# A change to a kernel

A Trainium2 kernel in raw Bass. Each change is traced through the code before it is run; then its result is given, and at the end why.

## The inputs

The reference program's inputs, by name, type and shape:

~~~text
L0_attn_x: float32 [1, 1024, 256]
L0_attn_W_cq: float32 [256, 192]
L0_attn_q_norm_w: float32 [192]
L0_attn_q_norm_b: float32 [192]
L0_attn_W_q: float32 [192, 3072]
L0_attn_W_ckv: float32 [256, 3072]
L0_attn_kv_norm_w: float32 [128]
L0_attn_kv_norm_b: float32 [128]
L0_attn_W_kv: float32 [128, 256]
L0_attn_W_o: float32 [2048, 256]
L0_attn_W_ip: float32 [256, 1024]
L0_attn_W_ig: float32 [256, 8]
L0_attn_W_sq: float32 [128, 128]
L0_attn_W_sk: float32 [128, 128]
L0_attn_W_sv: float32 [128, 128]
L0_attn_W_io: float32 [128, 256]
L0_ffn_W_up: float32 [1024, 256]
L0_ffn_W_gate: float32 [1024, 256]
L0_ffn_W_down: float32 [256, 1024]
~~~

## The kernel

This version passes the check below. Parts that the changes do not touch are left out, as marked.

~~~python
import concourse.bass as bass
from concourse import mybir
from contextlib import ExitStack
F32 = mybir.dt.float32
F32R = mybir.dt.float32r
BF16 = mybir.dt.bfloat16
U32 = mybir.dt.uint32
ALU = mybir.AluOpType
ACT = mybir.ActivationFunctionType
AX = mybir.AxisListType
S = 1024
D = 256
NH = 16
NP = NH // 2
NOPE = 128
# ... lines 16 to 21 left out
T = S // 128
K = D // 128
QLT = QL - 128
SCALE = float(HD) ** -0.5
SCALE_SIDE = float(128) ** -0.5
EPS = 1e-5
LOW, HIGH = -3.0e38, 3.0e38
# ... lines 29 to 40 left out
def attention_and_mlp(nc, x, xT, vec, W_cqg, W_qT, W_qpe, W_qps, W_ckv, kv_norm_w, W_kv, W_kvT, W_o,
                      W_ip, W_sq, W_sk, W_sv, W_io, W_upT, W_gateT, W_downT,
                      c_ident, c_cs, c_tok, c_blk, c_off, c_mean, out):
    top = ExitStack()
    with top:
        stack = [top]
        def sb(name, shape, dt=F32):
            return stack[-1].enter_context(nc.sbuf_tensor(name, shape, dt))
        def sem(name):
            return top.enter_context(nc.semaphore(name))
        SC = [top.enter_context(nc.psum_tensor(f"SC{i}", [128, 1024], F32)) for i in range(2)]
        J = [top.enter_context(nc.psum_tensor(f"J{i}", [128, 512], F32)) for i in range(NB)]
        acc = sb("acc", [128, T, D])
# ... lines 54 to 61 left out
        KK = [sb("KK0", [128, 2, S], F32R)]
# ... lines 63 to 84 left out
        vecs = sb("vecs", [128, 6])
# ... lines 86 to 104 left out
        KX, QX = sb("KX", [128, 2, S]), sb("QX", [128, 2, S])
# ... lines 106 to 119 left out
        KD, KL = [X[:, 0, :] for X in KK], [X[:, 1, :] for X in KK]
# ... lines 121 to 184 left out
        rk0_mul = [sem(f"rk0_mul{c}") for c in range(2)]
        rk0_ready = [sem(f"rk0_ready{c}") for c in range(2)]
# ... lines 187 to 198 left out
        hi = {k: sem(f"{k}_hi") for k in ("xs", "kt", "ab", "qn", "vs", "pv", "tc", "ht", "h2",
                                        "qm")}
        done = {k: sem(f"{k}_done") for k in
                ("xs", "qc", "qm", "kv", "kpe", "qp", "qps", "kt", "ab", "qn", "vs", "pv", "wo", "side", "tc",
                 "wb", "rw", "wtot", "ht", "h2")}
# ... lines 204 to 216 left out
        qm_scaled, kt_scaled = [sem(f"qm_scaled{c}") for c in range(4)], sem("kt_scaled")
# ... lines 218 to 229 left out
        rs_ready = sem("rs_ready")
        tp_ready, pt_lo = ready["tc"], done["tc"]
        io_hi, io_ready = sem("io_hi"), sem("io_ready")
        row_added = sem("row_added")
        side_dve = sem("side_dve")
        side_exp = sem("side_exp")
        PER = {"xs": 4, "qc": T, "qm": 4, "kv": 4, "kpe": 2, "qp": 2, "qps": 2, "kt": 2, "ab": 1, "qn": 2,
               "vs": 1, "pv": 4, "wo": 4, "side": 13, "tc": NCH, "wb": 1, "rw": 1, "wtot": 3, "ht": 2}
        def count(kind, unit, c):
            if kind == "rw":
                return unit - 1
            return PER[kind] * unit + c + 1
        PAIR_KINDS = ("io", "kv", "kpe", "qp", "kvn", "kvn2", "ropek", "ropeq", "wkv", "wqp")
        def unit(kind, off, p):
            if kind in ("wtot", "ht"):
                return off
            return p + off if kind in PAIR_KINDS else 2 * p + off
# ... lines 247 to 264 stand in the diff
            more = not last
            slots = [[] for _ in range(T)]
            def add(i, cond, *steps):
                if cond:
                    slots[i].extend(steps)
            if first and b == 0:
                return FIRST_HEAD
            def mlp_steps():
                if b == 0:
                    add(0, True, ("wld", 0, 0), ("wld", 0, 1))
# ... lines 275 to 287 stand in the diff
            def late_steps():
                add(4, True, ("ln1", 0, 0))
                add(5, True, ("ln1n", 0, 0))
                add(6, True, ("ht", 0, 0), ("ln1", 0, 1))
                add(7, True, ("ug", 0, 0), ("ug", 0, 1), ("ln1n", 0, 1))
            add(0, tail, *t(m, 7), ("wo", m, 2))
            add(1, tail, ("pv", m, 3))
            add(1, True, *t(h, 0))
            if b == 0:
                add(0, True, ("kvn2", 0, 2))
                add(0, more, ("wkv", 1, 0))
                add(1, True, ("stk", n, 0), ("stq", n, 0), ("kvn2", 0, 3), ("vs", n, 0))
                add(2, True, *t(h, 1), ("wo", m, 3))
                add(2, True, ("kt", n, 0), ("kt", n, 1))
                add(3, more, ("kpe", 1, 0))
                add(3, True, ("pv", h, 0), *t(h, 2), ("ab", n, 0))
                add(4, more, ("kpe", 1, 1), ("ropek", 1, 0))
                add(4, True, *t(h, 3), ("wo", h, 0), ("rw", n, 0))
                add(4, last, ("io0", 0, 0))
                add(4, True, ("qn", n, 0))
                add(4, more, ("wosp", h + 2, 0), ("wqn", h + 2, 0), ("wqp", 1, 0))
                add(5, more, ("kv", 1, 0))
                add(5, True, ("pv", h, 1), *t(h, 4), ("qn", n, 1))
                add(6, more, ("kv", 1, 1))
                add(6, True, *t(h, 5), ("wo", h, 1))
                add(6, last, ("rw", 2, 0))
                add(6, more, ("kv", 1, 2))
                add(7, more, ("kv", 1, 3))
# ... lines 316 to 338 stand in the diff
                add(6, more and not first, ("io", 1, 0))
                add(6, True, *t(h, 5), ("wo", h, 1))
                add(6, more, ("rw", n, 0))
                add(7, more, ("wosp", h + 2, 0), ("wqn", h + 2, 0))
                add(7, True, ("pv", h, 2), *t(h, 6))
# ... lines 344 to 349 left out
            for i in range(T):
                e = min(exp_at[b][i], len(slots[i]))
                s += [("qk", h, i), *slots[i][:e], ("exp", h, i), *slots[i][e:]]
            return s
        def pair_steps(first=False, last=False):
            return head_steps(0, first, last) + head_steps(1, first, last)
# ... lines 356 to 370 stand in the diff
        def one(kind, n):
            return (kind, 0, n)
        def mlp_steps_of(n):
            a = [one("ug", n), one("m", n - 2)]
            q, e = divmod(n - LAG, ET)
# ... lines 376 to 381 left out
        EPILOGUE = [("wo", NH - 1, 2), *t(NH - 1, 7), one("ug", 2), one("ht", 1), one("m", 0), one("ug", 3), ("pv", NH - 1, 3),
                    one("m", 1), one("ln1", 2), one("ug", 4), one("m", 2), ("wo", NH - 1, 3), one("ln1n", 2), one("ug", 5),
# ... lines 384 to 388 left out
        BANKED = tuple(k for k in PER if k not in ("vs", "xs", "qc"))
        def banked(steps):
            return [s for s in steps if s[0] in BANKED or s[0] == "skip"]
        FIRST, MID, LAST = pair_steps(first=True), pair_steps(), pair_steps(last=True)
# ... lines 393 to 412 left out
        def half(c):
            return slice(512 * c, 512 * c + 512)
# ... lines 415 to 425 left out
        def _(sp):
            sp.dma_start(r_cq, W_cqg.rearrange("(k p) n -> p k n", p=128)).then_inc(ld_cq, 16)
            for c in (0, 2):
                sp.dma_start(KX[:, :, quarter(c)], xT.rearrange("(k p) n -> p k n", p=128)[:, :, quarter(c)]).then_inc(ld_xt[c], 16)
# ... lines 430 to 435 left out
            def stack(kind, u, p, b):
                r, other = slice(64 * b, 64 * b + 64), slice(64 * (1 - b), 64 * (1 - b) + 64)
                hold(sp, sc_ready, T * (u - 1))
                if kind == "stk":
                    sp.wait_ge(rk_ready, p + 1)
                    for rows in (r, other):
                        sp.dma_start(KK[b][rows, :, :].bitcast(F32), RK[r, :, :].bitcast(F32)).then_inc(stacked[b], 16)
# ... lines 443 to 446 left out
            def load(kind, u):
# ... lines 448 to 455 left out
                if kind == "wqn":
                    wait(sp, wqn_ready, u)
                    rows = W_qT[bass.ds(u * NOPE, NOPE), :]
                    sp.dma_start(r_qn[:, :, :].rearrange("p r n -> p (r n)"), rows).then_inc(ld_qn, 16)
# ... lines 460 to 463 left out
            def swap_first(X, evicted, c, swapped):
                sp.wait_ge(evicted, c + 1)
                for e in range(2):
                    sp.dma_start(X[e::2, 1, half(c)], X[1 - e::2, 0, half(c)]).then_inc(swapped[c], 16)
# ... lines 468 to 490 left out
            def run(steps, p):
                for kind, off, c in steps:
# ... lines 493 to 501 left out
                    if kind == "wld":
                        src = (W_upT, W_gateT, W_downT)[c].rearrange("(k p) n -> p k n", p=128)
                        if c == 2:
                            sp.wait_ge(ready["kt"], PER["kt"] * NH)
                            sp.wait_ge(done["vs"], NH + 1)
# ... lines 507 to 523 left out
        def rope(eng, X, hi_, lo_, swapped, mul, rdy, u):
# ... lines 525 to 536 left out
            eng.tensor_tensor(lo_[:, :], X[:, 0, :], hi_[:, :].bitcast(F32), ALU.subtract).then_inc(rdy, 1)
# ... lines 538 to 543 left out
        def rope_q_first(eng, c):
            q, (x0, x1) = half(c), roped_q(c)
            eng.wait_ge(ld_cs[c], 16)
            eng.wait_ge(ready["qp"], c + 1)
            eng.tensor_tensor(x0, J[bank_of[("qp", 0, c)]][:, :], cosT[:, q], ALU.mult).then_inc(done["qp"], 1)
            eng.wait_ge(ready["qps"], c + 1)
            eng.tensor_tensor(x1, J[bank_of[("qps", 0, c)]][:, :], sinT[:, q], ALU.mult).then_inc(done["qps"], 1)
            eng.wait_ge(done["qp"], c + 1)
            eng.wait_ge(done["qps"], c + 1)
# ... lines 553 to 556 left out
            eng.tensor_tensor(QS[0][64:128, q], x0[0:64, :], QS[0][0:64, q].bitcast(F32), ALU.subtract).then_inc(rq0_ready, 1)
        @blk1.gpsimd
        def _(gp):
# ... lines 560 to 571 left out
            gp.tensor_tensor(Wcql[:, :, :], r_cq, Wcqh[:, :, :].bitcast(F32), ALU.subtract).then_inc(cq_ready, 1)
            def split(loaded, n_loaded, raw, wh, wl, wh_done, wl_done, used, n_used, u):
# ... lines 574 to 577 left out
                gp.tensor_tensor(wl, raw, wh.bitcast(F32), ALU.subtract).then_inc(wl_done, 1)
# ... lines 579 to 583 left out
            def run(steps, p):
                for kind, off, c, bank in steps:
# ... lines 586 to 596 left out
                    if kind == "wqpl":
                        gp.wait_ge(wqp_hi, 1)
                        gp.tensor_tensor(Wqpl[:, :, :, :], r_qp[:, :, :, :], Wqph[:, :, :, :].bitcast(F32), ALU.subtract).then_inc(wqp_ready, 1)
                        gp.wait_ge(wqp_hi, 2)
                        gp.tensor_tensor(Wqsl, r_qps.rearrange("p (r n) -> p r n", r=2), Wqsh.bitcast(F32), ALU.subtract).then_inc(wqp_ready, 1)
# ... lines 602 to 607 left out
                    if kind == "vs":
# ... lines 609 to 612 left out
                        gp.tensor_copy(Vh[b][:, :, :], v).then_inc(hi["vs"], 1)
                        gp.wait_ge(hi["vs"], u + 2)
                        gp.tensor_tensor(Vl[b][:, :, :], v, Vh[b][:, :, :].bitcast(F32), ALU.subtract).then_inc(done["vs"], 1)
                    if kind == "vsh":
                        q = slice(4 * c, 4 * c + 4)
                        gp.wait_ge(kvn_done, c + 1)
                        gp.tensor_copy(Vh[0][:, q, :], kvraw[:, q, tile(0)]).then_inc(hi["vs"], 1)
                        gp.wait_ge(hi["vs"], c + 1)
                        gp.tensor_tensor(Vl[0][:, q, :], kvraw[:, q, tile(0)], Vh[0][:, q, :].bitcast(F32), ALU.subtract).then_inc(done["vs"], 1)
                    if kind == "tern":
# ... lines 623 to 626 left out
                        gp.tensor_scalar(low[c % 2], raw[w][:, half(j)], nthr[:, w:w + 1], None, ALU.is_lt).then_inc(low_done, 1)
                    if kind == "m":
                        gp.wait_ge(hh_done, c + 1)
                        gp.tensor_tensor(Hl[c % HB], hid[c % 4], Hh[c % HB].bitcast(F32), ALU.subtract).then_inc(hl_done, 1)
# ... lines 631 to 655 left out
                    if kind == "rks":
# ... lines 657 to 659 left out
                        gp.tensor_tensor(KX[:, 1, q], KX[:, 1, q], sinT[:, q], ALU.mult).then_inc(rk0_mul[c], 1)
                    if kind == "rkrows":
                        q = half(c)
                        gp.wait_ge(rk0_mul[c], 3)
                        gp.tensor_copy(RKh[:, q], KX[:, 0, q]).then_inc(head1_hi, 1)
                        gp.wait_ge(head1_hi, c + 3)
                        gp.tensor_tensor(RKl[:, q], KX[:, 0, q], RKh[:, q].bitcast(F32), ALU.subtract).then_inc(head1_lo, 1)
                        if c == 1:
                            for n in range(2):
                                gp.wait_ge(rk0_ready[n], 2)
                            gp.wait_ge(head1_lo, 4)
                            gp.sem_inc(rk_ready, 1)
                    if kind == "rqrows":
# ... lines 673 to 676 left out
                        gp.tensor_tensor(RQl[:, q], x0, RQh[:, q].bitcast(F32), ALU.subtract).then_inc(head1_lo, 1)
# ... lines 678 to 681 left out
                    if kind == "rkm":
                        X, q = KX, half(c)
                        gp.tensor_tensor(X[:, 0, q], X[:, 0, q], cosT[:, q], ALU.mult).then_inc(rk0_mul[c], 1)
                        gp.wait_ge(rk0_mul[c], 2)
                        gp.tensor_tensor(X[:, 0, q], X[:, 0, q], X[:, 1, q], ALU.add).then_inc(rk0_mul[c], 1)
# ... lines 687 to 704 left out
        def _(pe):
# ... lines 706 to 710 left out
            def qk(h, pair, b, i):
                first = isinstance(pair, int) and pair == 0 and b == 0
                if first and i % 4 == 0:
                    c = i // 4
                    pe.wait_ge(done["qn"], count("qn", h, c))
                    pe.wait_ge(done["kt"], count("kt", h, c))
                    pe.wait_ge(rk0_ready[c], 2)
                    pe.wait_ge(rq0_ready, c + 1)
                if i == 0 and not first:
                    pe.wait_ge(done["qn"], count("qn", h, 1))
                    pe.wait_ge(done["kt"], count("kt", h, 1))
# ... lines 722 to 740 left out
            def pv(h, b, g, o):
                if isinstance(h, int) and h == 0:
                    if g % 2 == 0:
                        pe.wait_ge(done["vs"], g // 2 + 1)
                elif g == 0:
                    pe.wait_ge(done["vs"], h + 2)
# ... lines 747 to 751 left out
            def side(c, o):
                w = done["side"]
                if c == 0 or c == 1:
                    pe.wait_ge(qc_norm[c], 2 - c)
                    for t in range(4):
                        last = pe.transpose(o[0:8, tile(t)], gts[:, 4 * c + t, :], ident[:, :])
                    return last
                if c == 2:
                    pe.wait_ge(side_dve, 4)
                    return mm(o[:, 0:64], lhsT=ones8, rhs=i8d[:, :], start=True, stop=True)
                if c in (3, 4):
                    pe.wait_ge(side_dve, 5)
                    pe.wait_ge(ld_x, 16)
                    for t in range(T):
                        last = mm(o[:, 0:64], lhsT=acc[:, t, tile(c - 3)], rhs=oneh[:, t, :], start=t == 0, stop=t == T - 1)
                    return last
                pe.wait_ge(w, c - 1 if c == 6 else c)
                if c in (5, 6):
                    if c == 5:
                        pe.wait_ge(ld_wip, 16)
                    for h in range(4):
                        q = 4 * (c - 5) + h
                        for k in range(K):
                            last = mm(o[:, 8 * h:8 * h + 8], lhsT=wip[:, k, tile(q)], rhs=selT[:, k, 8 * q:8 * q + 8],
                                      start=k == 0, stop=k == K - 1)
                    return last
                if c == 7:
                    pe.wait_ge(ld_ws, LD_WS)
                    mm(o[:, 0:64], lhsT=wside[:, 0, :], rhs=istT, start=True, stop=True)
                    return mm(o[:, 64:128], lhsT=wside[:, 1, :], rhs=istT, start=True, stop=True)
                if c == 8:
                    return mm(o[0:64, 0:128], lhsT=istT, rhs=wside[:, 2, :], start=True, stop=True)
                if c == 9:
                    return mm(o[0:64, 0:64], lhsT=sqT, rhs=skT, start=True, stop=True)
                if c == 10:
                    pe.wait_ge(side_dve, 9)
                    return mm(o[0:64, 0:8], lhsT=sp_s, rhs=mean8[:, :], start=True, stop=True)
                if c == 11:
                    return mm(o[:, 0:8], lhsT=svs, rhs=pms[:, :], start=True, stop=True)
                return mm(o[:, 0:8], lhsT=wside[:, 3, :], rhs=soT[:, :], start=True, stop=True)
            def use(kind, off, c, bank, p):
# ... lines 793 to 836 left out
                if kind == "qp":
                    if c == 0:
                        pe.wait_ge(wqp_ready, 1 if isinstance(u, int) and u == 0 else u + 2)
                    if isinstance(u, int) and u == 0:
                        pe.wait_ge(done["qm"], 2 * c + 2)
# ... lines 842 to 858 left out
                if kind == "qn":
                    if c == 0:
                        pe.wait_ge(done["ab"], u + 1)
                    if isinstance(u, int) and u == 0:
                        pe.wait_ge(done["qm"], 2 * c + 2)
# ... lines 864 to 884 left out
                if kind == "wo":
                    pe.wait_ge(done["pv"], count("pv", u, c))
# ... lines 887 to 894 left out
            def up_gate(n):
# ... lines 896 to 903 left out
                if n % 4 < 2 and n < 4:
                    pe.wait_ge(exp_done, T * NH - 1)
                elif n < 4:
                    pe.wait_ge(exp_done, T * NH)
# ... lines 908 to 916 left out
            def down(n):
                q, e = divmod(n, ET)
                pe.wait_ge(hl_done, n + 1)
                if n == 0:
                    pe.wait_ge(tern_done, 12)
                    pe.wait_ge(done["wo"], PER["wo"] * NH)
# ... lines 923 to 934 left out
            def late_transposes(c):
                pe.wait_ge(ln_done, c + 1)
                pe.wait_ge(done["wo"], PER["wo"] * NH)
# ... lines 938 to 940 left out
            def run(steps, p, before):
                prev = list(before)
                for kind, off, c, bank in steps:
# ... lines 944 to 953 left out
                    elif kind in BANKED_ALL:
                        free = prev[-NB]
                        if free is not None and kind != "skip":
                            pe.wait_ge(done[free[0]], count(*free))
# ... lines 958 to 984 left out
        def _(act):
            for c in (1, 3):
                act.dma_start(KX[:, :, quarter(c)], xT.rearrange("(k p) n -> p k n", p=128)[:, :, quarter(c)]).then_inc(ld_xt[c], 16)
            act.dma_start(ident[:, :], c_ident).then_inc(ld_vec, 16)
            act.dma_start(vecs[:, :], vec).then_inc(ld_vec, 16)
            def copy(o, i):
                return act.activation(o, i, ACT.Copy)
            def hidden_hi(n):
                act.wait_ge(hid_done, n + 1)
                wait(act, dn_ready, n - HB + 1)
                copy(Hh[n % HB], hid[n % 4]).then_inc(hh_done, 1)
            def run(steps, p):
                for kind, off, c, bank in steps:
                    u, b = unit(kind, off, p), off % 2
                    o = J[bank] if bank is not None else None
                    if kind == "exp":
# ... lines 1001 to 1005 left out
                        act.activation(Pb[i % 2][:, w], SC[i % 2][:, s], ACT.Exp, bias=nm[:, i % 2:i % 2 + 1],
                                       scale=-1.0, accum_out=sm[:, b, i:i + 1]).then_inc(exp_done, 1)
                    if kind == "qmb" and c == 3:
                        kind, o = "qm", J[bank_of[("qm", 0, c)]]
                    if kind in ready and not (kind in ("side", "wb", "wtot", "wo", "rw", "h2", "qc") or
                                              kind in ("qp", "qps") and isinstance(u, int) and u == 0):
                        act.wait_ge(ready[kind], count(kind, u, c))
# ... lines 1013 to 1027 left out
                    if kind in ("ht", "h2"):
# ... lines 1029 to 1031 left out
                        for k in range(K):
                            ins = copy(hTh[k][:, 256 * c:256 * c + 256], o[:, 256 * k:256 * k + 256])
                        ins.then_inc(hi[kind], 1)
                    if kind == "m":
                        act.wait_ge(ug_ready, c + 1)
                        wait(act, tt_done, c - 3)
                        act.activation(sg[c % 4], up_of(c), ACT.Sigmoid, scale=scl[:, 0:1]).then_inc(sg_done, 1)
# ... lines 1039 to 1042 left out
                    if kind == "xs":
                        act.wait_ge(ld_xt[c], 16)
                        copy(xTh[:, :, quarter(c)], KX[:, :, quarter(c)]).then_inc(hi["xs"], 1)
                    if kind == "cs":
                        for n in range(2):
                            act.dma_start(CS[:, :, half(n)], c_cs[:, :, half(n)]).then_inc(ld_cs[n], 16)
                    if kind == "qnm":
                        act.wait_ge(qc_neg, 2 * c + 2)
                        end = (2, 8)[c]
                        for t in range(4 * c, end):
                            act.activation(qcn[t], qc_out(t)[:, 0:QL], ACT.Identity, bias=qnmr[:, t:t + 1], scale=rsd[:, t:t + 1])
                        copy(gts[:, 4 * c:end, :], gates_of(c)[:, 0:end - 4 * c, :]).then_inc(qc_norm[c], 1)
# ... lines 1055 to 1066 stand in the diff
                        copy(Wqnh[:, :, :], r_qn[:, :, :]).then_inc(wqn_hi, 1)
                        act.wait_ge(ld_o, 16)
                        copy(Woh[:, :], r_o[:, :]).then_inc(wo_hi, 1)
                        act.wait_ge(ld_qp, 16)
                        copy(Wqph[:, :, :, :], r_qp[:, :, :, :]).then_inc(wqp_hi, 1)
                        act.wait_ge(ld_qs, 16)
                        copy(Wqsh, r_qps.rearrange("p (r n) -> p r n", r=2)).then_inc(wqp_hi, 1)
                        act.wait_ge(wkv_scaled, 1)
                        copy(Wkh[:, :], r_wkv).then_inc(hi_w, 1)
                    if kind == "rk":
# ... lines 1077 to 1082 stand in the diff
                        if c == 0 and isinstance(u, int) and u == 1:
                            act.wait_ge(ready["side"], 7)
                        copy(KX[:, 0, half(c)], o[:, :]).then_inc(done["kpe"], 1)
                    if kind == "kv":
                        if c == 0:
                            wait(act, done["vs"], 2 * u + 1 if not (isinstance(u, int) and u == 0) else 0)
                        copy(kvraw[:, 2 * c:2 * c + 2, :].rearrange("p t n -> p (t n)"), o[:, :]).then_inc(done["kv"], 1)
                    if kind == "kvn2":
# ... lines 1091 to 1095 left out
                        for t in range(4 * (c % 2), 4 * (c % 2) + 4):
                            v = kvraw[:, t, tile(hh)]
                            n = 2 * t + hh
                            ins = act.activation(v, v, ACT.Identity, bias=nmr[:, n:n + 1], scale=rstd[:, n:n + 1])
                        ins.then_inc(kvn_done, 1)
                    if kind == "qp" and not (isinstance(u, int) and u == 0):
                        if c == 0:
                            wait(act, rq_ready, u)
                        if c == 0 and isinstance(u, int) and u == 1:
                            act.wait_ge(done["side"], 13)
                        copy(QX[:, 0, half(c)], o[:, :]).then_inc(done["qp"], 1)
                    if kind == "kt":
                        if isinstance(u, int) and u == 0 and c == 0:
                            act.wait_ge(ld_vec, 32)
                        act.activation(o[:, :], o[:, :], ACT.Identity, bias=kvb[:, :], scale=kvw[:, :]).then_inc(kt_scaled, 1)
                        act.wait_ge(kt_scaled, count(kind, u, c))
                        copy(KNh[b][:, half(c)], o[:, :]).then_inc(hi["kt"], 1)
                    if kind == "ab":
                        copy(ABh[b][:, :], o[:, :]).then_inc(hi["ab"], 1)
                    if kind == "qn":
                        copy(QNh[b][:, half(c)], o[:, :]).then_inc(hi["qn"], 1)
                    if kind == "pv":
                        wait(act, ready["wo"], 4 * u + c - 1)
                        copy(ATh[c % 2][:, :], o[:, 0:256]).then_inc(hi["pv"], 1)
                    if kind == "side" and c in (0, 1):
                        act.wait_ge(ready["side"], c + 1)
                        act.wait_ge(head1_lo, 1)
                        act.wait_ge(rq0_ready, 1)
                        copy(gT[:, half(c)], o[0:8, :]).then_inc(done["side"], 1)
                    if kind == "side" and c == 9:
                        act.wait_ge(side_dve, 7)
                        act.activation(sp_s, o[0:64, 0:64], ACT.Exp, bias=smx[:, 1:2], scale=SCALE_SIDE,
# ... lines 1128 to 1135 left out
        def _(dve):
            def o_of(kind, c):
                return J[bank_of[(kind, 0, c)]][:, :]
            def lo(kind, u, c, o, i, h):
                dve.wait_ge(hi[kind], count(kind, u, c))
                dve.tensor_tensor(o, i, h.bitcast(F32), ALU.subtract).then_inc(done[kind], 1)
            def side(c, o):
                if c in (2, 3, 4, 5, 6, 7, 8, 9, 10, 11, 12):
                    n = count("side", 0, c)
                    dve.wait_ge(ready["side"], n)
                if c == 2:
# ... lines 1147 to 1159 stand in the diff
                    dve.tensor_tensor(i8d[:, :].rearrange("p (h k) -> p h k", h=8), a,
                                      blk[:, :].rearrange("p (h k) -> p h k", h=8), ALU.mult).then_inc(side_dve, 1)
                if c == 2:
                    cp(idxb, o[:, 0:64]).then_inc(d, 1)
                    dve.wait_ge(d, 3)
# ... lines 1165 to 1176 left out
                if c == 9:
                    dve.tensor_tensor_reduce(out=o[0:64, 0:64], in0=o[0:64, 0:64], in1=off64[:, :], scale=1.0, scalar=LOW,
# ... lines 1179 to 1191 left out
                if c == 12:
                    dve.wait_ge(done["wb"], 1)
                    dve.tensor_scalar(ioT[:, :], o[:, 0:8], kvbias[:, :], None, ALU.add).then_inc(d, 1)
            def run(steps, p):
                for kind, off, c, bank in steps:
                    u, b = unit(kind, off, p), off % 2
                    o = J[bank] if bank is not None else None
                    if kind == "qk":
# ... lines 1200 to 1204 left out
                        dve.tensor_tensor_reduce(out=SC[i % 2][:, s], in0=SC[i % 2][:, s], in1=mask[:, 128 * (7 - i):S],
                                                 scale=-SCALE, scalar=HIGH, op0=ALU.add, op1=ALU.min,
# ... lines 1207 to 1228 left out
                    if kind == "qms":
                        dve.wait_ge(ready["qm"], c + 1)
                        dve.wait_ge(ld_vec, 32)
                        o = o_of("qm", c)[0:64, :]
                        dve.tensor_scalar(o, o, vecs[0:64, 2:3], vecs[0:64, 3:4], ALU.mult, ALU.add).then_inc(qm_scaled[c], 1)
                    if kind in ("qm", "qmb"):
                        q, o = half(c // 2), o_of("qm", c)
                        if c % 2 == 0:
                            lo("qm", 0, c, qcl[:, q], o[:, :], qch[:, q])
                        else:
                            lo("qm", 0, c, qcs[64:128, q], o[0:64, :], qcs[0:64, q])
                    if kind in ("kvnh", "kvag"):
# ... lines 1241 to 1248 left out
                    if kind == "w0":
                        dve.wait_ge(wqn_hi, 1)
                        dve.tensor_tensor(Wqnl[:, :, :], r_qn[:, :, :], Wqnh[:, :, :].bitcast(F32), ALU.subtract).then_inc(wqn_ready, 1)
                        dve.wait_ge(wo_hi, 1)
                        dve.tensor_tensor(Wol[:, :], r_o[:, :], Woh[:, :].bitcast(F32), ALU.subtract).then_inc(wo_split, 1)
                    if kind == "w0k":
# ... lines 1255 to 1264 stand in the diff
                            for hh in range(2):
                                ins = dve.bn_stats(bst[:, t, hh, :], kvraw[:, t, tile(hh)])
                        ins.then_inc(bn_done, 1)
                    if kind == "ropeq" and isinstance(u, int) and u == 0:
                        rope_q_first(dve, c)
# ... lines 1270 to 1275 left out
                    if kind == "wtot":
                        w = slice(c, c + 1)
                        dve.wait_ge(ready["wtot"], c + 1)
                        dve.tensor_copy(asum[:, 2 * c:2 * c + 2], o[:, 0:2]).then_inc(done["wtot"], 1)
                        dve.wait_ge(done["wtot"], c + 1)
# ... lines 1281 to 1287 left out
                    if kind == "tern":
# ... lines 1289 to 1294 left out
                        dve.scalar_tensor_tensor(dst, v, thr[:, w:w + 1], lw, ALU.is_gt, ALU.subtract).then_inc(tern_done, 1)
# ... lines 1296 to 1335 left out
                    if kind == "ln1":
                        dve.wait_ge(done["wo"], count("wo", NH - 1, c))
# ... lines 1338 to 1350 left out
                    if kind in ("ht", "h2"):
                        dve.wait_ge(hi[kind], c + 1 if kind == "ht" else c - 1)
                        o = J[c] if kind == "h2" else o
                        for k in range(K):
                            q = slice(256 * c, 256 * c + 256)
                            ins = dve.tensor_tensor(hTl[k][:, q], o[:, 256 * k:256 * k + 256], hTh[k][:, q].bitcast(F32),
                                                    ALU.subtract)
                        ins.then_inc(done[kind], 1)
                    if kind == "wb":
                        dve.wait_ge(ready["wb"], 1)
                        dve.tensor_copy(kvbias[:, :], o[:, 0:1]).then_inc(done["wb"], 1)
                    if kind == "kt":
                        lo("kt", u, c, KNl[b][:, half(c)], o[:, :], KNh[b][:, half(c)])
                    if kind == "ab":
                        lo("ab", u, c, ABl[b][:, :], o[:, :], ABh[b][:, :])
                    if kind == "qn":
                        lo("qn", u, c, QNl[b][:, half(c)], o[:, :], QNh[b][:, half(c)])
                    if kind == "io":
                        if isinstance(u, int) and u == 1:
                            dve.wait_ge(done["side"], 13)
                            dve.tensor_copy(ioThl[:, :, 0], ioT[:, :]).then_inc(io_hi, 1)
                            dve.wait_ge(io_hi, 1)
                            dve.tensor_tensor(ioThl[:, :, 1], ioT[:, :], ioThl[:, :, 0].bitcast(F32), ALU.subtract).then_inc(io_hi, 1)
                            dve.wait_ge(io_hi, 2)
                        pair = ioThl[:, bass.ds(u, 1), :].rearrange("p a n -> p (a n)")
                        dve.tensor_copy(iocol[:, :], pair.bitcast(F32)).then_inc(io_ready, 1)
                    if kind == "io0":
                        dve.wait_ge(ready["rw"], NH - 2)
                        dve.tensor_copy(iocol[:, :], ioThl[:, 0, :].bitcast(F32)).then_inc(io_ready, 1)
                    if kind == "rw":
                        dve.wait_ge(ready["rw"], count("rw", u, 0))
# ... lines 1382 to 1387 stand in the diff
                    if kind == "pv":
                        lo("pv", u, c, ATl[c % 2][:, :], o[:, 0:256], ATh[c % 2][:, :])
                    if kind == "wo":
                        dve.wait_ge(ready["wo"], count("wo", u, c))
                        dve.reciprocal(rs[:, b, 2 * c:2 * c + 2], sm[:, b, 2 * c:2 * c + 2]).then_inc(rs_ready, 1)
                        if isinstance(u, int) and u == 0 and c == 0:
                            dve.wait_ge(ready["side"], 5)
                        if isinstance(u, int) and u == NH - 1:
                            dve.wait_ge(row_added, c + 1)
                        dve.wait_ge(rs_ready, count("wo", u, c))
                        for t in range(2):
                            a = acc[:, 2 * c + t, :]
                            ins = dve.scalar_tensor_tensor(a, o[:, D * t:D * t + D], rs[:, b, 2 * c + t:2 * c + t + 1], a,
                                                           ALU.mult, ALU.add)
                        ins.then_inc(done["wo"], 1)
# ... lines 1403 to 1409 stand in the diff
                run(numbered(MID), p)
            run(numbered(LAST), NP - 1)
            run(EPI, 0)
        block.close()
        stack.pop()
# ... lines 1415 to 1469 left out
        args.append(nc.dram_tensor(name, a.shape, mybir.dt.from_np(a.dtype), kind="ExternalInput").ap())
# ... lines 1471 to 1474 left out
~~~

## The check

Each version is built for the chip and then run in the instruction-level simulator with its race detector on. The run must end, and the outputs must be finite and agree with the reference within bounds. A version can fail by a data race, a semaphore race, a deadlock, NaN or inf, wrong values, a read of memory that it has not written, or a refusal by the build. The simulator fills memory that was never written with NaN and refuses most reads of bytes that still belong to an earlier tile.

## Change 1, to the kernel above

~~~diff
--- before.py
+++ after.py
@@ -247,18 +247,19 @@
         def t(h, i):
             return [("tc", h, n) for n in range(CH0[i], CH0[i + 1])]
         FIRST_HEAD = [
-            ("qk", 0, 0), ("exp", 0, 0), ("qmb", 0, 2), ("qmb", 0, 3),
-            ("qk", 0, 1), ("side", 0, 0), ("side", 0, 1), ("exp", 0, 1), ("kvs", 0, 3), ("kvag", 0, 1), *t(0, 0), ("rk", 0, 1),
-            ("qk", 0, 2), ("exp", 0, 2), ("qp", 0, 1), ("qps", 0, 1), ("ropeq", 0, 1), ("kvn2", 0, 1), *t(0, 1),
+            ("qk", 0, 0), ("exp", 0, 0), ("qmb", 0, 2),
+            ("qk", 0, 1), ("qmb", 0, 3), ("side", 0, 0), ("side", 0, 1), ("exp", 0, 1), ("kvs", 0, 3), ("kvag", 0, 1), *t(0, 0),
+            ("rk", 0, 1),
+            ("qk", 0, 2), ("rkl", 0, 1), ("exp", 0, 2), ("qp", 0, 1), ("qps", 0, 1), ("ropeq", 0, 1), ("kvn2", 0, 1), *t(0, 1),
             ("qk", 0, 3), ("qn", 0, 1), ("rqrows", 0, 1), ("kt", 0, 1), ("exp", 0, 3), ("rkrows", 0, 0), ("rkrows", 0, 1),
-            ("ab", 1, 0), ("pv", 0, 0), *t(0, 2), ("top8", 0, 0), ("kvn2", 0, 2), ("vsh", 0, 1), ("wkv", 1, 0),
-            ("qk", 0, 4), ("exp", 0, 4), ("side", 0, 2), *t(0, 3), ("stk", 1, 0), ("stq", 1, 0), ("kvn2", 0, 3), ("vs", 1, 0),
-            ("kt", 1, 0), ("side", 0, 3),
-            ("qk", 0, 5), ("pv", 0, 1), ("exp", 0, 5), ("kt", 1, 1), ("side", 0, 4), ("wosp", 2, 0), ("wqn", 2, 0), ("wqp", 1, 0),
-            *t(0, 4), ("qn", 1, 0), ("wo", 0, 0),
-            ("qk", 0, 6), ("side", 0, 5), ("exp", 0, 6), ("qn", 1, 1), *t(0, 5), ("wo", 0, 1), ("side", 0, 6), ("kv", 1, 0),
-            ("qk", 0, 7), ("kpe", 1, 0), ("side", 0, 7), ("exp", 0, 7), ("kv", 1, 1), ("pv", 0, 2), *t(0, 6),
-            ("side", 0, 8), ("kpe", 1, 1), ("kv", 1, 2), ("kv", 1, 3), ("side", 0, 9)]
+            ("ab", 1, 0), ("pv", 0, 0), *t(0, 2), ("kvn2", 0, 2), ("vsh", 0, 1), ("wkv", 1, 0),
+            ("qk", 0, 4), ("exp", 0, 4), ("top8", 0, 0), *t(0, 3), ("stk", 1, 0), ("stq", 1, 0), ("kvn2", 0, 3), ("vs", 1, 0),
+            ("qn", 1, 0), ("top8", 0, 1), ("kt", 1, 0), ("top8", 0, 2), ("qn", 1, 1),
+            ("qk", 0, 5), ("pv", 0, 1), ("exp", 0, 5), ("top8", 0, 3), ("kt", 1, 1), ("side", 0, 2), *t(0, 4), ("side", 0, 3),
+            ("wosp", 2, 0), ("wqn", 2, 0), ("wqp", 1, 0), ("side", 0, 4), ("wo", 0, 0),
+            ("qk", 0, 6), ("side", 0, 5), ("exp", 0, 6), *t(0, 5), ("side", 0, 6), ("wo", 0, 1), ("kv", 1, 0), ("kpe", 1, 0),
+            ("qk", 0, 7), ("kpe", 1, 1), ("ropek", 1, 0), ("side", 0, 7), ("exp", 0, 7), ("kv", 1, 1), ("side", 0, 8), ("pv", 0, 2),
+            *t(0, 6), ("kv", 1, 2), ("side", 0, 9), ("kv", 1, 3)]
         def head_steps(b, first, last):
             h, n, m = b, b + 1, b - 1
             tail = not (first and b == 0)
@@ -275,13 +276,18 @@
                     add(1, True, ("wabs", 0, 0))
                     add(2, True, ("wabs", 0, 1))
                     add(3, True, ("wtot", 0, 0), ("wld", 0, 2), ("wabs", 0, 2))
-                    add(4, True, ("wabs", 0, 3), ("tern", 0, 0), ("tern", 0, 1), ("wosp", 2, 0))
-                    add(5, True, ("wtot", 0, 1), ("tern", 0, 2), ("tern", 0, 3))
-                    add(6, True, ("tern", 0, 4), ("tern", 0, 5), ("wabs", 0, 4), ("wosp", 3, 0))
-                    add(7, True, ("tern", 0, 6), ("tern", 0, 7), ("wabs", 0, 5))
+                    add(4, True, ("wabs", 0, 3), ("tern", 0, 0), ("wosp", 2, 0))
+                    slots[5].insert(0, ("tern", 0, 1))
+                    add(5, True, ("wtot", 0, 1), ("tern", 0, 2))
+                    slots[6].insert(0, ("tern", 0, 3))
+                    add(6, True, ("tern", 0, 4), ("wabs", 0, 4), ("wosp", 3, 0))
+                    slots[7].insert(0, ("tern", 0, 5))
+                    add(7, True, ("tern", 0, 6), ("wabs", 0, 5))
                 else:
+                    slots[0].insert(0, ("tern", 0, 7))
                     add(0, True, ("wtot", 0, 2))
-                    add(1, True, ("rowadd", 0, 0), ("rowadd", 0, 1), ("rowadd", 0, 2), ("rowadd", 0, 3), ("tern", 0, 8))
+                    add(1, True, ("rowadd", 0, 0), ("rowadd", 0, 1), ("tern", 0, 8))
+                    add(2, True, ("rowadd", 0, 2), ("rowadd", 0, 3))
                     add(2, True, ("tern", 0, 9))
                     add(3, True, ("tern", 0, 10))
                     add(4, True, ("tern", 0, 11))
@@ -316,23 +322,26 @@
                 add(7, True, ("pv", h, 2), *t(h, 6))
             else:
                 add(0, last, ("rw", 3, 0))
-                add(1, first, ("side", 0, 10))
-                add(2, first, ("side", 0, 11))
-                add(3, first, ("side", 0, 12))
+                add(0, first, ("side", 0, 10))
+                add(1, first, ("side", 0, 11))
+                add(2, first, ("side", 0, 12))
                 add(0, more and not first, ("qp", 1, 0))
                 add(0, more, ("kvn", 1, 0))
-                add(0, first, ("ropek", 1, 0))
                 add(1, more and not first, ("qp", 1, 1), ("ropeq", 1, 0))
-                add(1, more, ("kvn2", 1, 0), ("stk", n, 0))
+                add(1, more and not first, ("kvn2", 1, 0))
+                add(1, more, ("stk", n, 0))
                 add(2, True, *t(h, 1), ("wo", m, 3))
-                add(3, first, ("qp", 1, 0), ("qp", 1, 1), ("ropeq", 1, 0))
-                add(2, more, ("kvn2", 1, 1))
-                add(3, more, ("kt", n, 0))
+                add(2, first, ("qp", 1, 0), ("qp", 1, 1), ("ropeq", 1, 0))
+                add(2, more and not first, ("kvn2", 1, 1))
+                add(3, more and not first, ("kt", n, 0))
                 add(3, True, ("pv", h, 0), *t(h, 2))
-                add(3, more, ("kt", n, 1))
+                add(3, more and not first, ("kt", n, 1))
+                add(3, first, ("ab", n, 0), ("kvn2", 1, 0))
                 add(4, True, *t(h, 3), ("wo", h, 0))
-                add(4, more, ("ab", n, 0))
+                add(4, more and not first, ("ab", n, 0))
+                add(4, first, ("kvn2", 1, 1), ("kt", n, 0))
                 add(5, True, ("pv", h, 1), *t(h, 4))
+                add(5, first, ("kt", n, 1))
                 add(5, more, ("qn", n, 0), ("vs", n, 0), ("stq", n, 0))
                 add(4, first, ("io", 1, 0))
                 add(6, more, ("qn", n, 1))
@@ -356,15 +365,15 @@
         def each(kind, *cs):
             return [(kind, 0, c) for c in cs]
         PRO_PE = (each("qc", 0, 1, 2, 3) + each("kpe", 0) + each("qc", 4, 5, 6, 7) + each("kv", 0, 1) + each("qm", 0, 1) +
-                  each("ab", 0) + each("kpe", 1) + each("qp", 0) + each("qps", 0) + each("qn", 0) + each("kv", 2, 3) +
-                  each("kt", 0) + each("qm", 2, 3) + each("wb", 0))
+                  each("ab", 0) + each("kpe", 1) + each("qp", 0) + each("qps", 0) + each("qn", 0) + each("kv", 2) +
+                  each("kt", 0) + each("kv", 3) + each("qm", 2, 3) + each("wb", 0))
         PRO_ACT = (each("xs", 0, 1, 2, 3) + each("cs", 0) + each("w0", 0) + each("kpe", 0) + each("qnm", 0) + each("kv", 0, 1) +
                    each("qm", 0, 1) + each("ab", 0) + each("qnm", 1) + each("kpe", 1) + each("rk", 0) + each("qn", 0) +
-                   each("kvn2", 0) + each("kv", 2) + each("kt", 0) + each("kv", 3) + each("qm", 2))
+                   each("kvn2", 0) + each("kv", 2) + each("kt", 0) + each("rkl", 0) + each("kv", 3) + each("qm", 2))
         PRO_DVE = (each("xs", 0, 1, 2, 3) + each("qc", 0, 1, 2, 3) + each("w0p", 0) + each("w0", 0) + each("qnm", 0) +
                    each("w0k", 0) + each("qc", 4, 5, 6, 7) + each("kvs", 0) + each("qms", 1) + each("qm", 0, 1) + each("kvs", 1) +
-                   each("kvnh", 0) + each("ab", 0) + each("ropeq", 0) + each("qn", 0) + each("rk", 0) + each("kvs", 2) +
-                   each("kt", 0) + each("qms", 3) + each("wb", 0))
+                   each("kvnh", 0) + each("ab", 0) + each("ropeq", 0) + each("qn", 0) + each("rk", 0) + each("kt", 0) +
+                   each("kvs", 2) + each("wb", 0))
         PRO_POOL = (each("wkp", 0) + each("wkv", 0) + each("qrs", 0) + each("wqpl", 0) + each("rks", 0) + each("qrs", 1) +
                     each("rkm", 0) + each("kvnh", 0) + each("rks", 1) + each("rkm", 1) + each("rqrows", 0) + each("vsh", 0) +
                     each("kvnh", 1) + [("wqn", 1, 0), ("wosp", 1, 0)])
@@ -1055,12 +1064,11 @@
                     if kind == "qm":
                         if c == 0:
                             act.wait_ge(ld_vec, 32)
-                        if c % 2 == 0:
-                            z = c % 2
-                            act.activation(o[:, :], o[:, :], ACT.Identity, bias=vecs[:, 2 * z + 1:2 * z + 2],
-                                           scale=vecs[:, 2 * z:2 * z + 1]).then_inc(qm_scaled[c], 1)
+                        z, rows = c % 2, slice(0, 128) if c % 2 == 0 else slice(0, 64)
+                        if c != 1:
+                            act.activation(o[rows, :], o[rows, :], ACT.Identity, bias=vecs[rows, 2 * z + 1:2 * z + 2],
+                                           scale=vecs[rows, 2 * z:2 * z + 1]).then_inc(qm_scaled[c], 1)
                         act.wait_ge(qm_scaled[c], 1)
-                        rows = slice(0, 128) if c % 2 == 0 else slice(0, 64)
                         copy((qch if c % 2 == 0 else qcs)[rows, half(c // 2)], o[rows, :]).then_inc(hi["qm"], 1)
                     if kind == "w0":
                         act.wait_ge(ld_qn, 16)
@@ -1077,6 +1085,9 @@
                         act.wait_ge(rk0_mul[c], 3)
                         for rows in (slice(0, 64), slice(64, 128)):
                             copy(KD[0][rows, half(c)], KX[0:64, 0, half(c)]).then_inc(rk0_mul[c], 1)
+                    if kind == "rkl":
+                        act.wait_ge(rk0_ready[c], 1)
+                        copy(KL[0][64:128, half(c)], KL[0][0:64, half(c)].bitcast(F32)).then_inc(rk0_ready[c], 1)
                     if kind == "kpe":
                         if c == 0:
                             wait(act, rk_ready, u)
@@ -1147,13 +1158,16 @@
                     dve.wait_ge(rq_ready, 1)
                 cp = dve.tensor_copy
                 d = done["side"]
-                if c == "top8":
+                if c == "top0":
                     dve.wait_ge(d, 2)
                     dve.max(m8[:, :], gT).then_inc(side_dve, 1)
+                if c == "top1":
                     dve.wait_ge(side_dve, 1)
                     dve.max_index(i8[:, :], m8[:, :], gT).then_inc(side_dve, 1)
+                if c == "top2":
                     dve.wait_ge(side_dve, 2)
                     cp(i8f[:, :], i8[:, :]).then_inc(side_dve, 1)
+                if c == "top3":
                     dve.wait_ge(side_dve, 3)
                     a = i8f[:, :].rearrange("p (a k) -> p a k", a=1).to_broadcast([8, 8, 8])
                     dve.wait_ge(ld_side, LD_SIDE)
@@ -1255,10 +1269,9 @@
                         dve.wait_ge(hi_w, 1)
                         dve.tensor_tensor(Wkl[:, :], r_wkv, Wkh[:, :].bitcast(F32), ALU.subtract).then_inc(w0_ready, 1)
                     if kind == "rk":
-                        dve.wait_ge(rk0_mul[c], 5)
-                        for rows in (slice(0, 64), slice(64, 128)):
-                            dve.tensor_tensor(KL[0][rows, half(c)], KX[0:64, 0, half(c)], KD[0][0:64, half(c)].bitcast(F32),
-                                              ALU.subtract).then_inc(rk0_ready[c], 1)
+                        dve.wait_ge(rk0_mul[c], 4)
+                        dve.tensor_tensor(KL[0][0:64, half(c)], KX[0:64, 0, half(c)], KD[0][0:64, half(c)].bitcast(F32),
+                                          ALU.subtract).then_inc(rk0_ready[c], 1)
                     if kind == "kvs" or kind == "kv" and not (isinstance(u, int) and u == 0):
                         dve.wait_ge(done["kv"], 4 * u + c + 1)
                         for t in range(2 * c, 2 * c + 2):
@@ -1382,6 +1395,7 @@
                         dve.tensor_tensor(row[:, :], o[:, 0:D], row[:, :], ALU.add).then_inc(done["rw"], 1)
                     if kind == "rowadd":
                         dve.wait_ge(done["rw"], NH)
+                        dve.wait_ge(done["wo"], count("wo", NH - 2, c))
                         a = acc[:, 2 * c:2 * c + 2, :]
                         rb = row[:, :].rearrange("p (a n) -> p a n", a=1).to_broadcast([128, 2, D])
                         dve.tensor_tensor(a, a, rb, ALU.add).then_inc(row_added, 1)
@@ -1403,7 +1417,7 @@
                     if kind == "side":
                         side(c, o)
                     if kind == "top8":
-                        side("top8", o)
+                        side(f"top{c}", o)
             run(placed(PRO_DVE), 0)
             run(numbered(FIRST), 0)
             with dve.Fori(1, NP - 1) as p:
~~~

### Trace

1. Hunks in order.
 - FIRST_HEAD: `qmb 3` goes after `qk 1`; `("rkl", 0, 1)` is new; `top8` becomes four steps; `qn 1` goes ahead of `kt 1`; `kpe 1` and `ropek 1` move up.
 - mlp_steps: `tern` steps are inserted at slot fronts, and `rowadd` 2 and 3 go to slot 2.
 - head 1: sides 10 to 12, `qp`, `kvn2`, `kt` and `ab` are reordered for `first`.
 - PRO lists: PE `kt 0` precedes `kv 3`; ACT gains `rkl 0`; DVE loses `qms 3` and swaps `kvs 2` with `kt 0`.
 - ACT `qm`: c == 3 is scaled here.
 - ACT `rkl`: copies KL[0] rows 0:64 to 64:128, and increments rk0_ready[c].
 - DVE side: `top0` to `top3`, semaphore side_dve.
 - DVE `rk`: waits for 4, one subtract.
 - DVE `rowadd`: new wait on done["wo"].
 - DVE dispatch: `side(f"top{c}", o)`.

2. Is rk0_mul[c] >= 4 enough for DVE `rk`? The increments are rks 1, rkm multiply 2, rkm add 3, then two ACT copies under `act.wait_ge(rk0_mul[c], 3)`. The first copy writes rows 0:64 of KD[0] and brings 4. DVE reads `KD[0][0:64, half(c)]` and KX[0:64], both complete at 4. The second copy only reads KX and writes rows 64:128. The Trainium skill describes ScalarE as a strict FIFO, so the value 4 cannot come from the second copy. The read is covered.

3. Does rk0_ready[c] >= 2 still mean all four quarters of KK[0]? DVE's one subtract brings 1. ACT then runs `act.wait_ge(rk0_ready[c], 1)` and copies rows 0:64 to 64:128, bringing 2. That ACT copy follows the second KD copy in the same FIFO, so 2 covers KD[0][64:128] too. PE waits `pe.wait_ge(rk0_ready[c], 2)` at i = 0 and i = 4; Pool's rkrows c == 1 waits for both. No increment is lost or doubled. The new copy has an SBUF F32 view as input and an F32R output, a shape of copy that ScalarE supports from partitions 0 to 64; the values are already rounded, so copying keeps them.

4. Can `rkl` block ACT for ever? Prologue: ACT is `rk 0, qn 0, kvn2 0, kv 2, kt 0, rkl 0, kv 3`; DVE is `ropeq 0, qn 0, rk 0, kt 0, kvs 2`. DVE `rk 0` needs ACT `rk 0`, `qn 0` and earlier steps, all ahead of `rkl 0`. In the first head DVE `rk 1` stands before `qk 2`, ACT `rkl 1` after it. DVE reaches `rk 1` through `qmb 3`, `kvs 3` and t(0,0), whose ACT parts come earlier. No cycle.

5. Does the prologue bank order close? Two SC tensors of 4 KiB a partition take four banks, so J can have at most four; take four. PE runs `qn0, kv2, kt0, kv3, qm2, qm3, wb0`. Four back, kv2 needs kpe1, kt0 needs qp0, kv3 needs qps0, qm2 needs qn0, qm3 needs kv2, wb0 needs kt0. The needed DVE `ropeq`, `qn` and `kt` steps precede `wb` on DVE. After wb0, sides 0 and 1 need qm2 and qm3, then tc needs wb0; DVE does both qmb steps before it reaches those tc steps. Fewer J banks would change these pairs, but NB is on an omitted line.

6. `qm 3`: who replaces `qms 3`? ACT turns qmb with c == 3 into "qm", waits ready["qm"] >= 4, and with z = 1 and rows 0:64 uses scale vecs[0:64, 2:3] and bias vecs[0:64, 3:4], the columns of the removed DVE line. The removed ld_vec wait is covered by ACT's `act.wait_ge(ld_vec, 32)` at c == 0. qm_scaled[3] gets one increment. c == 1 still has its DVE scaling. The DVE read waits on hi["qm"] = 4. PSUM ownership passes ACT to DVE with no overlap.

7. `top8` split: increments 1, 2, 3, 4 with waits d >= 2, then 1, 2, 3, as before. The names f"top0" to f"top3" match all four tests. `top3` precedes `side 2` in slot 5, and PE waits side_dve 4. Between them DVE has qk 5 and pv 1, which PE issues before side 2. It closes.

8. Slots 4 to 7: `qn 1` before `kt 1` keeps each kind's c order, so the counts hold, and done["ab"] >= 2 comes from `ab 1` in slot 3. `wo 0` on DVE waits ready["side"] 5, and PE issues side 4 just before it. ACT `kpe 1` waits ready["side"] >= 7; side 6 now stands before `kv 1, kpe 1`. ACT `kv 1` waits done["vs"] 3, from two vsh and one vs.

9. Is `ropek 1` too early? Its SP swap follows kpe's eviction, which has passed rk_ready 1 and ready["side"] 7. `stk 1`, the reader of pair 0's RK, is earlier on SP. The rope body and the buffers sharing KX's second plane are on omitted lines, so its guards cannot all be checked.

10. Head 1, first pair: sides 10, 11, 12 take slots 0, 1, 2, and `qp 1` follows side 12. ACT waits done["side"] 13, produced by DVE's side 12 earlier in the list. `ab 2`, `kvn2`, `kt 2` precede `qn 2` and `vs 2`. The banked step count is unchanged and the tail (`pv 2`, t(h,6)) is the same, so the loop entry matches.

11. Does `rowadd` wait on its own later work? Its new target is 4*14 + c + 1, written by DVE `wo` of head 14. In LAST head 1, c = 2 is in slot 0 and c = 3 is `add(2, True, *t(h, 1), ("wo", m, 3))`. rowadd 2 and 3 are also in slot 2. No call to mlp_steps appears in the printed additions, so it falls in the omitted lines after them, which appends rowadd behind `wo 3`. On that reading 57 to 60 are reached in time, and row_added 1 to 4 precede head 15's `wo` in slot 4 and later. The wait adds order on acc.

12. `tern`: front insertions give 0, 1, 2, 3, 4, 5, 6, then 7 and 8 to 11 in head 1, ascending on both engines. tern 4 follows wtot 1 in slot 5; tern 8 follows wtot 2 in slot 0. The shift of exp positions only moves ACT's exp relative to later steps, and t(h, i) stays in later slots than exp i.

13. Forecast: the riskiest new access is PE's read of KL[0][64:128], closed by rk0_ready reaching 2 only through ACT's `rkl`. Remaining doubt lies with omitted rope guards, KX sharing and the mlp_steps call site. No certain fault is found; a pass is expected.

Verdict before the run: it passes the check (chance of passing: 77 in 100).

### Result

The version passed the check. It also gave the right result on a Trainium2 chip.

## Why change 1 passed

A near version failed with a data race:

~~~text
RaceCondition: Single-core race (core 0)
READ(acc) without proper synchronization with prior op WRITE(acc) which is DVE instruction #1121, but this READ is only synchronized with DVE instructions through #1120.
Prior Instruction I-5479 : DVE TensorScalarPtr wait:S[rs_ready]>=60 out=[dt.float32@acc_set+1536:[[2048, 128], [1, 256]]] in=[dt.float32@J1_set:[[512, 128], [1, 256]], dt.float32@rs_set+6:[[16, 128], [1, 1]], dt.float32@acc_set+1536:[[2048, 128], [1, 256]]] op0=AluOpType.mult reverse0=False op1=AluOpType.add reverse1=False apply_transpose=False is_tensor_scalar_addr=False is_scalar_tensor_tensor=True is_tensor_tensor_scan=False negate_second_output=False 
[cut]
~~~

From that version to this one:

~~~diff
--- before.py
+++ after.py
@@ -1396,4 +1396,5 @@
                     if kind == "rowadd":
                         dve.wait_ge(done["rw"], NH)
+                        dve.wait_ge(done["wo"], count("wo", NH - 2, c))
                         a = acc[:, 2 * c:2 * c + 2, :]
                         rb = row[:, :].rearrange("p (a n) -> p a n", a=1).to_broadcast([128, 2, D])
~~~

The easiest place to break is `("rowadd", 0, 3)`, moved into slot 2 beside `("wo", m, 3)`. In the last pair m is 14; that `wo` writes `acc` tiles 6 and 7, and `rowadd` 3 reads `acc[:, 2 * c:2 * c + 2, :]`, the same tiles. Both run on DVE.

The rule is on the Trainium skill's VectorE page: the DRAIN does not make a same-engine read-after-write safe. The added `dve.wait_ge(done["wo"], count("wo", NH - 2, c))` asks for 4*14 + 3 + 1 = 60, and that increment sits on the second `scalar_tensor_tensor`, the last write.

The near version lacks only this line. Its message names the write at `acc_set+1536`, which is 6*256, under `rs_ready` >= 60: `wo` of head 14, c = 3, t = 0. The reader's id is cut, so `rowadd` 3 is the likely one. Coverage through #1120 fits the reciprocal, whose `rs_ready` was waited on; #1121 is the first write after it.

Before the change all four `rowadd` steps stood in slot 1, ahead of that `wo`. There `dve.wait_ge(rs_ready, count("wo", u, c))` waited on a DVE instruction issued after `rowadd` and so covered it. The place where `mlp_steps` is called is left out, but the message fits `rowadd` following `wo`.

The trace in hindsight. Step 11 decided it: targets 57 to 60 are right, and the `wo` comes first. It says only "The wait adds order on acc", without naming the same-engine hazard, and step 13 calls the KL[0] read the riskiest, a different place.

Step 7 is false in "Between them DVE has qk 5 and pv 1": between `top3` and `side 2` stands `("kt", 1, 1)`; `qk 5` and `pv 1` come before `top3`. Its conclusion holds.

Step 5 rested on a guessed NB of four, step 9 on omitted rope guards, step 11 on the unseen call of `mlp_steps`. The pass shows that none of these breaks this version; it does not show NB.

To carry over. When a DVE step that reads and rewrites a buffer is moved from before to after another DVE update of the same bytes, check for a wait on the increment of that update's last write or of a later DVE compute instruction, or an explicit drain; a wait met by an earlier DVE instruction does not cover it.
